# A change to a kernel

A Trainium2 kernel in raw Bass. Each change is traced through the code before it is run; then its result is given, and at the end why.

## The inputs

The reference program's inputs, by name, type and shape:

~~~text
x: float32 [64, 32, 512]
itok_B_3_7: int32 [64]
itok_B_2_6: int32 [64]
L0_cond_weight: float32 [8, 512, 512]
L0_ffn_gate: float32 [8, 16]
L0_ffn_kernel: float32 [512, 512]
L0_ffn_bias: float32 [512]
L0_ffn_lora_A: float32 [16, 32, 512]
L0_ffn_lora_B: float32 [16, 512, 32]
L0_ffn_lora_A_shared: float32 [32, 512]
L0_ffn_lora_B_shared: float32 [512, 32]
L1_cond_W_gate: float32 [1376, 512]
L1_cond_W_up: float32 [1376, 512]
L1_cond_W_down: float32 [512, 1376]
L1_cond_A_gate: float32 [1, 16, 16, 512]
L1_cond_B_gate: float32 [1, 16, 1376, 16]
L1_cond_A_up: float32 [1, 16, 16, 512]
L1_cond_B_up: float32 [1, 16, 1376, 16]
L1_cond_A_down: float32 [1, 16, 16, 1376]
L1_cond_B_down: float32 [1, 16, 512, 16]
L1_ffn_W: float32 [512, 512]
L1_ffn_b: float32 [512]
L1_ffn_A: float32 [64, 512]
L1_ffn_B: float32 [512, 64]
L1_ffn_gate_w: float32 [4, 512]
L1_ffn_gate_b: float32 [4]
~~~

## The kernel

This version passes the check below. Parts that the changes do not touch are left out, as marked.

~~~python
from contextlib import ExitStack
import numpy as np
import concourse.bass as bass
from concourse import mybir
F32 = mybir.dt.float32
F32R = mybir.dt.float32r
I32 = mybir.dt.int32
U32 = mybir.dt.uint32
ACT = mybir.ActivationFunctionType
ALU = mybir.AluOpType
AX = mybir.AxisListType
P = 128
ITEMS, ITEM_T, D = 64, 32, 512
TOKENS = ITEMS * ITEM_T
C = D // P
N_COND = 8
GROUPS, N_LORA, RANK0 = 8, 16, 32
BI = 4
BT = BI * ITEM_T
NBLK = (ITEMS + N_COND * (BI - 1)) // BI
SLOTS = NBLK * BI
# ... lines 22 to 27 left out
RMAX = RANKS[-1]
NR = len(RANKS)
RS = RMAX + NR
LINKS = 9 + NR
TB = 512
NTB = TOKENS // TB
# ... lines 34 to 36 left out
RING = 4
AHEAD = 3
# ... lines 39 to 44 left out
HALF = P // 2
# ... lines 46 to 62 left out
def constants():
# ... lines 64 to 85 left out
    slot = p % HALF // RANK1
# ... lines 87 to 95 left out
def two_layers(nc, a, out):
    with ExitStack() as ctx:
        base = -(-nc.sbuf_base // LINE) * LINE
        top = {"at": base}
        def sb(name, shape, dt, at=None):
            size = 4 * int(np.prod(shape[1:]))
            if at is None:
                at = top["at"]
                top["at"] = at + -(-size // 32) * 32
            return nc.alloc_sbuf_tensor_at(name, list(shape), dt, offset=at)
        def pair(name, shape, at=None):
# ... lines 107 to 128 left out
        xs_hi = sb("xs_t_hi", [P, AHEAD, C, BI, ITEM_T], F32R, at=xt_at)
        xs_lo = sb("xs_t_lo", [P, AHEAD, C, BI, ITEM_T], F32R, at=xt_at + AHEAD * 4 * D)
# ... lines 131 to 137 left out
        h0 = sb("h0", [P, RING, D], F32)
# ... lines 139 to 185 left out
        w_raw = sb("cond_w_raw", [P, N_COND, C * D], F32)
# ... lines 187 to 190 left out
        ids0 = sb("ids0", [ITEMS, 1], I32)
# ... lines 192 to 197 left out
        w_order = sb("w_order", [1, N_COND], I32)
# ... lines 199 to 226 left out
        onehot = sb("onehot", [ITEMS, N_COND], F32)
        over = sb("over", [ITEMS, N_COND, ITEMS // BI], F32)
        nblk = sb("nblk", [ITEMS, N_COND], F32)
        earlier = sb("earlier_n", [ITEMS, N_COND, N_COND], F32)
        start = sb("start", [ITEMS, N_COND], F32)
        place = sb("place", [ITEMS, N_COND], F32)
        own = sb("own", [ITEMS, N_COND], F32)
        sel_g = sb("sel_g", [P, AHEAD, BI], F32)
# ... lines 235 to 240 stand in the diff
        empty = sb("empty", [P, SLOTS], F32)
        dummy = sb("dummy_s", [P, SLOTS], F32)
        item_s = sb("item_s", [P, SLOTS], F32)
        sel_s = sb("sel_s", [P, NBLK, BI], F32)
        row_s = sb("row_s", [P, NBLK], F32)
        key = sb("key", [ITEMS, N_COND], F32)
        ahead = sb("ahead", [ITEMS, N_COND, N_COND], F32)
        w_slot = sb("w_slot", [ITEMS, N_COND], F32)
        own_w = sb("own_w", [ITEMS, N_COND], F32)
        item_w = sb("item_w", [ITEMS, 1], F32)
        at_slot = sb("at_slot", [1, N_COND, N_COND], F32)
# ... lines 252 to 304 left out
        idx_down = sb("idx_down", [P, NTB, NF], U32)
        assert top["at"] <= w_end
        psD = psum("psD", [P, 4, TB])
        psT = psum("psT", [P, TB])
        psG = psum("psG", [P, TB])
        psU = psum("psU", [P, TB])
        psX = psum("psX", [P, TB])
# ... lines 312 to 317 stand in the diff
        X1 = ((first_hi, first_lo),) + ((x1_hi, x1_lo),) * (NTB - 1)
        def cst(name, rows=P):
            return const[0:rows, CONST_AT[name]:CONST_AT[name] + CONST_W[name]]
        def sixteen(rows=P):
            return [rows, NBIN, N_ADP]
        h0_dram = nc.dram_tensor("h0_scratch", [TOKENS + SLOTS * ITEM_T, D], F32, kind="Internal").ap()
# ... lines 324 to 331 stand in the diff
            w_hi_s w_lo_s xs_hi xs_lo c_ps c_out0 c_out1 c_st0 c_st1 c_st2 c_st3 c_far0 c_far1 c_far2 c_far3
            wf_hi_s wf_lo_s
            h0_in0 h0_in1 h0t_ps h0t_hi h0t_lo ae_s be_s ae_l be_l t0_ps t0_m t0_hi t0_lo x1_ps x1_f x1_hi_s x1_lo_s
            fix_in at_ps at_hi_s at_lo_s tg_ps tg_m tg_hi_s tg_lo_s bd_hi_s bd_lo_s
            gu_in dn_in ab_in0 ab_in1 ad_in0 ad_in1 gu_hi_s gu_lo_s bu_hi_s bu_lo_s dn_hi_s dn_lo_s
# ... lines 337 to 339 left out
        S = {n: sem(n) for n in names}
# ... lines 341 to 345 left out
        def last(fc, before=0):
# ... lines 347 to 356 left out
        def item_cols(eng, b):
            _, at = nc.values_load_multi_w_load_instructions(item_at[0:1, b * BI:b * BI + BI], engines=[eng.engine],
                                                             min_val=0, max_val=TOKENS - ITEM_T)
            return at
        def block_cols(eng, t, part=range(TB // BT)):
            cols = []
            for q in part:
                b = TB // BT * t + q
                _, at = nc.values_load_multi_w_load_instructions(item1_at[0:1, b * BI:b * BI + BI], engines=[eng.engine],
                                                                 min_val=0, max_val=TOKENS - ITEM_T)
# ... lines 367 to 384 left out
        def spot(b):
            return (h0_far if is_far(b) else h0)[:, b % RING, :]
# ... lines 387 to 400 left out
        def tokens_of(t):
            return slice(t * TB, t * TB + TB)
        @block.sync
        def _(sp):
            sp.dma_start(ids0[:], a["ids0"]).then_inc(S["ids0_in"], 16)
            for k in range(3):
                sp.dma_start(sh[k * RANK0:k * RANK0 + RANK0], a["shared"]).then_inc(S["shared_in"], 16)
            def load_x(t):
                sp.dma_start(x_all[:, :, tokens_of(t)], a["x_t"][t].rearrange("p (c n) -> p c n", c=C)
                             ).then_inc(S["x_all_in"], 16)
            load_x(0)
            load_x(1)
            def load_w(k):
                e = sp.value_load(w_order[0:1, k:k + 1], min_val=0, max_val=N_COND - 1)
# ... lines 415 to 431 stand in the diff
                    load_w(k)
                if k == 4:
                    sp.dma_start(kraw[:], a["kern"]).then_inc(S["kraw_in"], 16)
                    sp.dma_start(gate_v[:], a["gate"]).then_inc(S["gate_in"], 16)
            sp.dma_start(const[:, CONST_EARLY:], a["const"][:, CONST_EARLY:]).then_inc(S["small_in"], 16)
            sp.dma_start(bias[:], a["bias"]).then_inc(S["small_in"], 16)
            wide = slice(CONST_AT["adapter_no"], CONST_SORT)
# ... lines 439 to 450 left out
            def load_gu(fc, n):
                sp.wait_ge(S["gu_hi_s"], n)
                sp.wait_ge(S["gu_lo_s"], n)
                sp.dma_start(gu_raw[:], a["gu"][bass.ds(fc, 1), :, :].rearrange("f p n -> (f p) n")
# ... lines 455 to 460 left out
            def load_second():
                sp.wait_ge(S["x1_f"], C * NTB)
                sp.wait_ge(S["idx_tab_ready"], 4)
                sp.wait_ge(S["mask1_ready"], 1)
# ... lines 465 to 468 left out
            def body(t):
                def load(fc, j, par):
# ... lines 471 to 475 left out
                    sp.dma_start(dn_raw[:], a["dn"][bass.ds(fc, 1), :, :].rearrange("f p n -> (f p) n")
# ... lines 477 to 490 left out
        def _(pool):
            def low(dst, x, hi, s):
                pool.tensor_tensor(dst, x, hi, ALU.subtract).then_inc(s, 1)
# ... lines 494 to 505 stand in the diff
                scatter(b)
            multiplied(pool)
            pool.wait_ge(S["idx_tab_ready"], 4)
            def fixed(t):
# ... lines 510 to 512 left out
                for k, dst in enumerate((fix_a, fix_b)):
                    for g in range(NGT):
                        pool.indirect_dma_start(dst[:, g, :], None, fix_rows,
                                                bass.IndirectOffsetOnAxis(idx_fix[:, NGT * t + g, k:k + 1], 0)
                                                ).then_inc(S["fix_in"], 16)
            def rows(t, fc):
                par = fc % 2
                for g in range(NGT):
                    pool.indirect_dma_start(ab[:, par, g, :], None, a["ab"],
                                            bass.IndirectOffsetOnAxis(idx_tab[:, NGT * t + g, fc:fc + 1], 0)
                                            ).then_inc(S[f"ab_in{par}"], 16)
                pool.indirect_dma_start(ad_raw[:, par, :], None, a_rows,
                                        bass.IndirectOffsetOnAxis(idx_down[:, t, fc:fc + 1], 0)
# ... lines 526 to 555 left out
        def _(act):
            def high(dst, x, s, n=1):
                act.activation(dst, x, ACT.Copy).then_inc(s, n)
            act.dma_start(const[0:ITEMS, 0:CONST_SORT], a["const"][0:ITEMS, 0:CONST_SORT]).then_inc(S["const_in"], 16)
            act.dma_start(ids1[:], a["ids1"]).then_inc(S["ids1_in"], 16)
            act.dma_start(const[:, CONST_SORT:CONST_EARLY], a["const"][:, CONST_SORT:CONST_EARLY]
                          ).then_inc(S["ends_in"], 16)
            act.wait_ge(S["shared_in"], 48)
            high(sh_r[:], sh[:], S["sh_hi_s"])
            def folded(c):
                act.wait_ge(S["kern_ps"], c + 1)
                act.activation(kfold[:, c, :], psD[:, c, :], ACT.Copy).then_inc(S["kfold_s"], 1)
            def high_w(e):
                act.wait_ge(S[f"w_in{e}"], 16)
# ... lines 570 to 577 stand in the diff
                act.wait_ge(S["c_ps"], b - AHEAD + 1)
                for j in range(BI):
                    high(xs_hi[:, b % AHEAD, :, j, :], x_all[:, :, bass.ds(at[j], ITEM_T)], S["xs_hi"])
            def evacuate(b):
                act.wait_ge(S["c_ps"], b + 1)
# ... lines 583 to 601 stand in the diff
                    evacuate(b)
                if b + AHEAD < NBLK:
                    high_xs(b + AHEAD)
                if b in SPLIT_AT:
                    high_w(SPLIT_AT[b])
                if b == NBLK - 4:
                    act.wait_ge(S["lora_a_in"], 16)
                    multiplied(act, 16)
                    high(la_hi[:], lora_a[:], S["la_hi_s"])
                if b == NBLK - 2:
                    act.wait_ge(S["gsel_f"], 1)
                    high(g_hi[:], gsel[:], S["g_hi_s"])
            multiplied(act)
            act.wait_ge(S["lora_b_in"], 16)
            high(lb_hi[:], lora_b[:], S["lb_hi_s"])
            for j in range(2):
                act.wait_ge(S["aeff_ps"], j + 1)
                act.activation(a_eff[:, 2 * j:2 * j + 2, :],
                               (psG if j == 0 else psU)[:].rearrange("p (c n) -> p c n", c=2), ACT.Copy
                               ).then_inc(S["aeff_done"], 1)
            act.wait_ge(S["aeff_done"], 2)
            high(ae[:, :, 0:R2], ae_of(0), S["ae_s"])
            def high_kern(o):
                at = slice(o * P, o * P + P)
# ... lines 626 to 657 left out
            for t in range(NTB):
# ... lines 659 to 661 left out
                if t == 3:
                    act.wait_ge(S["item1_ready"], 1)
# ... lines 664 to 701 left out
            def body(t):
                taken, placed = [], []
                def step(fc, j, par):
# ... lines 705 to 722 left out
                    act.activation(silu[:], psG[:], ACT.Silu).then_inc(S["silu_s"], 1)
# ... lines 724 to 759 left out
            for t in range(NTB):
# ... lines 761 to 763 left out
                act.activation(scores[0:RMAX, :], psX[0:RMAX, :], ACT.Copy).then_inc(S["r_sb"], 1)
# ... lines 765 to 767 left out
                high(r64_hi[:], r64[:], S["xa_hi"])
# ... lines 769 to 771 left out
        def _(dve):
            def low(dst, x, hi, s):
                dve.tensor_tensor(dst, x, hi, ALU.subtract).then_inc(s, 1)
            done = [0]
            def then(ins):
                done[0] += 1
                ins.then_inc(S["sort_v"], 1)
                dve.wait_ge(S["sort_v"], done[0])
            def both(one, other):
                done[0] += 1
                one.then_inc(S["sort_v"], 1)
                then(other)
            dve.wait_ge(S["ids0_in"], 16)
            then(dve.tensor_copy(ids0f[:], ids0[:]))
            dve.wait_ge(S["const_in"], 16)
# ... lines 787 to 793 stand in the diff
                                   ALU.is_gt))
            then(dve.tensor_reduce(nblk[:], over[:], AX.X, ALU.add))
            then(dve.scalar_tensor_tensor(out=key[:], in0=nblk[:], scalar=-1.0, in1=cst("adapter_eighth", ITEMS),
# ... lines 797 to 830 stand in the diff
            for k in range(2):
# ... lines 832 to 837 stand in the diff
            dve.tensor_scalar(onehot1[:], cst("adapter_no", ITEMS), adapter1[:], None, ALU.is_equal
                              ).then_inc(S["onehot1_s"], 1)
            across = [P, NBIN, N_ADP]
            def keep_counts():
                dve.wait_ge(S["count1_ps"], 1)
                both(dve.tensor_copy(rank1[:], psU[0:ITEMS, 0:N_ADP]),
                     dve.tensor_copy(count1[:], psU[:, N_ADP:2 * N_ADP]))
            def count_bins():
                then(dve.tensor_tensor(tri[:], cst("adapter_no").unsqueeze(1).broadcast_to(across),
                                       cst("adapter_no").unsqueeze(2).broadcast_to(across), ALU.is_le))
                then(dve.tensor_scalar(miss[:, 1], count1[:], float(-BI), 0.0, ALU.add, ALU.max))
                then(dve.scalar_tensor_tensor(out=miss[:, 0], in0=miss[:, 1], scalar=float(BI), in1=count1[:],
                                              op0=ALU.add, op1=ALU.subtract))
                for k in range(2):
                    then(dve.tensor_tensor(pre[:, k], miss[:, k].unsqueeze(1).broadcast_to(across), tri[:], ALU.mult))
                then(dve.tensor_reduce(upto[:], pre[:], AX.X, ALU.add))
            def fill_bins():
                both(dve.tensor_tensor(below[:], upto[:], miss[:], ALU.subtract),
                     dve.tensor_tensor(far[:], upto[:, 0].unsqueeze(1).broadcast_to(across),
                                       upto[:, 1].unsqueeze(2).broadcast_to(across), ALU.is_lt))
                then(dve.scalar_tensor_tensor(out=cand[:], in0=far[:], scalar=FAR,
                                              in1=upto[:, 0].unsqueeze(1).broadcast_to(across),
# ... lines 860 to 894 left out
            def place_items():
# ... lines 896 to 901 left out
                then(dve.tensor_scalar(perm1[:], cst("slot_no", ITEMS)[:, 0:ITEMS], pos1[:], None, ALU.is_equal))
                dve.tensor_scalar(perm1_f[:], perm1[:], is_fill[:], None, ALU.mult).then_inc(S["perm1_s"], 1)
            def item_places():
                dve.wait_ge(S["pos1_ps"], 1)
                dve.tensor_scalar(item1_at[:], psX[0:1, 0:ITEMS], float(ITEM_T), None, ALU.mult
                                  ).then_inc(S["item1_ready"], 1)
                then(dve.tensor_tensor(slot1[:], psX[:, ITEMS:2 * ITEMS], cst("half_slot"), ALU.add))
                dve.tensor_scalar(mask1[:], slot1[:], cst("slot_of_row"), 0.5, ALU.is_equal, ALU.mult
                                  ).then_inc(S["mask1_ready"], 1)
            def gather_rows():
                then(dve.tensor_scalar(row_f[:], filler[:], float(N_ADP - 1), None, ALU.min))
                then(dve.tensor_tensor(row_b[:], row_f[:], cst("fill_row"), ALU.mult))
                then(dve.tensor_tensor(row_g[:], row_b[:], cst("own_row"), ALU.add))
                then(dve.tensor_reduce(idx_base[:], row_g[:].rearrange("p (g k) -> p g k", k=2), AX.X, ALU.add))
                dve.tensor_tensor(idx_tab[:], idx_base[:].unsqueeze(2).broadcast_to([P, GROUPS, NF]),
                                  cst("chunk_row").unsqueeze(1).broadcast_to([P, GROUPS, NF]), ALU.add
                                  ).then_inc(S["idx_tab_ready"], 1)
                dve.scalar_tensor_tensor(out=idx_fix[:], in0=idx_base[:].unsqueeze(2).broadcast_to([P, GROUPS, 2]),
                                         scalar=3.0, in1=cst("fix_row").unsqueeze(1).broadcast_to([P, GROUPS, 2]),
                                         op0=ALU.mult, op1=ALU.add).then_inc(S["idx_tab_ready"], 1)
                dve.wait_ge(S["idx_tab_ready"], 2)
                by_pair = idx_tab[:].rearrange("p (t g) f -> p t g f", g=NGT)
                for g, r in enumerate((slice(0, HALF), slice(HALF, P))):
# ... lines 925 to 932 stand in the diff
                                       cst("quadrant").unsqueeze(1).broadcast_to([P, NBLK, BI]), ALU.mult))
                then(dve.tensor_reduce(row_s[:], sel_s[:], AX.X, ALU.add))
                dve.tensor_scalar(idx_s[:], row_s[:], float(ITEM_T), cst("row_in_item"), ALU.mult, ALU.add
                                  ).then_inc(S["idx_ready"], 1)
# ... lines 937 to 942 stand in the diff
                dve.tensor_tensor(flat[1], X_BANK[b][:], flat[0], ALU.subtract).then_inc(S["xs_lo"], BI)
            def low_xs(b):
                at = item_cols(dve, b)
                for j in range(BI):
                    dve.wait_ge(S["xs_hi"], BI * b + j + 1)
                    low(xs_lo[:, b % AHEAD, :, j, :], x_all[:, :, bass.ds(at[j], ITEM_T)],
                        xs_hi[:, b % AHEAD, :, j, :], S["xs_lo"])
# ... lines 950 to 952 left out
                dve.tensor_copy(spot(b), psD[:, b % 4, :]).then_inc(S["c_out1"], 1)
            def low_w0(c):
                dve.wait_ge(S["w_hi_s"], c + 1)
# ... lines 956 to 968 stand in the diff
                if b + AHEAD < NBLK:
                    low_xs(b + AHEAD)
                if b in SPLIT_AT:
# ... lines 972 to 977 left out
                if b == NBLK - AHEAD:
                    dve.wait_ge(S["gate_in"], 16)
                    dve.tensor_tensor(gsel[:].rearrange("p k (g r) -> p (k g) r", r=RANK0),
                                      cst("delta").unsqueeze(1).broadcast_to([P, 4 * GROUPS, RANK0]),
                                      gate_v[:].rearrange("p k g -> p (k g)").unsqueeze(2)
                                      .broadcast_to([P, 4 * GROUPS, RANK0]), ALU.mult).then_inc(S["gsel_f"], 1)
                if b == NBLK - AHEAD + 1:
# ... lines 985 to 1012 left out
            def first_layer(t):
# ... lines 1014 to 1019 left out
                dve.tensor_tensor(r64_a[:], psX[:], cst("group_mask"), ALU.mult).then_inc(S["t0_m"], 1)
# ... lines 1021 to 1053 left out
            def low_first(k):
                half = slice(2 * k, 2 * k + 2)
                dve.wait_ge(S["x1_f"], C * (NTB - 1) + 2 * k + 2)
                for j, col in enumerate(taken):
                    i = j * ITEM_T
                    dve.wait_ge(S["x1_hi_s"], TB // ITEM_T * k + j + 1)
# ... lines 1060 to 1071 left out
            def low_x1(t, at):
                for j, col in enumerate(at):
                    i = j * ITEM_T
                    dve.wait_ge(S["x1_hi_s"], TB // ITEM_T * (t + 1) + j + 1)
                    low(x1_lo[:, :, i:i + ITEM_T], x_all[:, :, bass.ds(col, ITEM_T)], x1_hi[:, :, i:i + ITEM_T],
                        S["x1_lo_s"])
            def masked(dst, ps, r, t, s):
                items = TB // ITEM_T
                dve.tensor_tensor(dst.rearrange("p (i n) -> p i n", n=ITEM_T), ps.rearrange("p (i n) -> p i n", n=ITEM_T),
                                  mask1[r, t * items:t * items + items].unsqueeze(2)
                                  .broadcast_to([r.stop - r.start, items, ITEM_T]), ALU.mult).then_inc(s, 1)
# ... lines 1083 to 1103 left out
            dve.wait_ge(S["mask1_ready"], 1)
# ... lines 1105 to 1215 left out
        def _(pe):
            ident = cst("ident")
# ... lines 1218 to 1228 left out
            def both(hi, lo, *ix):
                return hi[ix], lo[ix]
            al = slice(None)
            pe.wait_ge(S["const_in"], 16)
# ... lines 1233 to 1246 stand in the diff
                      ).then_inc(S["sel1_ps"], 1)
            pe.wait_ge(S["sh_lo_s"], 2)
            for c in range(C):
                pe.matmul(psD[:, c, :], sh_r[:, 0, c * P:c * P + P], sh_r[:, 1, :], start=True, stop=True
                          ).then_inc(S["kern_ps"], 1)
            pe.wait_ge(S["onehot1_s"], 1)
            pe.matmul(psU[0:ITEMS, 0:N_ADP], cst("before", ITEMS), onehot1[:], start=True, stop=True)
            pe.matmul(psU[:, N_ADP:2 * N_ADP], cst("ones", ITEMS), onehot1[:], start=True, stop=True
                      ).then_inc(S["count1_ps"], 1)
            def warm(ps, n):
                for _ in range(n):
# ... lines 1258 to 1268 stand in the diff
                if b == 0:
                    pass
                elif b < W_EVERY * N_COND:
                    count = value(pe, e + C)
                    alone(pe)
# ... lines 1274 to 1280 stand in the diff
                    evacuated(pe, b - 4)
                ps = psD[:, b % 4, :]
# ... lines 1283 to 1288 stand in the diff
                    pe.matmul(ps, xl, w[0], start=False, stop=False)
                    mm = pe.matmul(ps, xh, w[1], start=False, stop=c == C - 1)
                    if b == 0 and c == 1:
                        turn_x(1)
# ... lines 1293 to 1300 stand in the diff
                if b == 0:
                    turn_x(2)
                e = after
            pe.wait_ge(S["g_lo_s"], 1)
            pe.wait_ge(S["la_lo_s"], 1)
            for c in range(C):
                ps = (psG, psU)[c // 2][:, (c % 2) * 256:(c % 2) * 256 + 256]
                for k in range(4):
                    mm = product(ps, both(la_hi, la_lo, al, k, slice(c * P, c * P + P)),
                                 both(g_hi, g_lo, al, k, al), k == 0, k == 3)
                if c % 2:
                    mm.then_inc(S["aeff_ps"], 1)
# ... lines 1313 to 1315 left out
            def two_blocks_b(j):
                for k in range(4):
                    mm = product(psD[:, j, :], both(g_hi, g_lo, al, k, slice(j * P, j * P + P)),
                                 both(lb_hi, lb_lo, al, k, al), k == 0, k == 3)
                mm.then_inc(S["beff_ps"], 1)
            two_blocks_b(0)
            pe.wait_ge(S["aeff_done"], 2)
            def turn_h0(t):
                pe.wait_ge(S[f"h0_in{t % 2}"], 16 * (t // 2 + 1))
                pe.wait_ge(S["t0_m"], t)
                if t == 3:
                    pe.wait_ge(S["item1_ready"], 1)
                    pe.wait_ge(S["mask1_ready"], 1)
                for c in range(C):
                    for s in range(SUB):
                        mm = pe.transpose(H0_BANK[c][:, s * P:s * P + P], TOK[t % 2][:, s, c * P:c * P + P], ident)
                    mm.then_inc(S["h0t_ps"], 1)
            turn_h0(0)
            two_blocks_b(1)
            def first_layer(t):
# ... lines 1336 to 1351 left out
                for c in range(C):
                    pe.wait_ge(S["h0t_lo"], C * t + c + 1)
                    pe.matmul(psX[:], ae[:, c, :], hi[:, c, :], start=c == 0, stop=False, skip_group_check=True)
                    mm = pe.matmul(psX[0:R2], ae[:, c, 0:R2], lo[:, c, :], start=False, stop=c == C - 1,
                                   skip_group_check=True)
                mm.then_inc(S["t0_ps"], 1)
                kern(0)
                if t == 2:
                    pe.wait_ge(S["t0_m"], t + 1)
                    pe.wait_ge(S["perm1_s"], 1)
                    pe.matmul(psX[:, 0:ITEMS], cst("item_no", ITEMS), perm1[:], start=True, stop=True)
                    pe.matmul(psX[:, ITEMS:2 * ITEMS], cst("ones", ITEMS), perm1_f[:], start=True, stop=True
                              ).then_inc(S["pos1_ps"], 1)
# ... lines 1365 to 1379 left out
            def turn_a(t):
# ... lines 1381 to 1383 left out
                for g in range(NGT):
                    for c in range(C):
                        mm = pe.transpose(A_BANK[g][:, c * P:c * P + P], fix_a[:, g, c * P:c * P + P], ident)
                    mm.then_inc(S["at_ps"], 1)
            for t in range(NTB):
                first_layer(t)
            def ranks(t):
# ... lines 1391 to 1394 left out
                for k in range(1 if t else 2):
                    for g in range(NGT):
                        cols = slice(g * GT, g * GT + GT)
                        pe.wait_ge(S["x1_lo_s"], items * (t + 1 if t else k) + GI * (g + 1))
                        for c in range(C) if t else range(2 * k, 2 * k + 2):
                            mm = product(psX[:, cols], both(at_hi, at_lo, al, g, slice(c * P, c * P + P)),
                                         both(*X1[t], al, c, cols), g == 0 and c == 0, c == C - 1)
                mm.then_inc(S["tg_ps"], 1)
            ranks(0)
            def body(t):
                def down(par, n, opens, closes):
# ... lines 1406 to 1408 left out
                    for g in range(NGT):
                        cols = slice(g * GT, g * GT + GT)
                        mm = stacked(psT[:, cols], ad[:, par, g * P:g * P + P], act_hi[:, par, cols],
                                     act_lo[:, par, cols], opens and g == 0, closes)
                    mm.then_inc(S["td_ps"], 1)
                    pe.wait_ge(S["dn_lo_s"], n)
                    for o in range(C):
                        mm = product(psD[:, o, :], both(dn_hi, dn_lo, al, par, slice(o * P, o * P + P)),
                                     both(act_hi, act_lo, al, par, al), opens, False)
                    mm.then_inc(S["dn_ps"], 1)
                def step(fc, j, par):
                    n = NF * t + fc
                    first = isinstance(fc, int) and fc == 0
                    def turn_down():
# ... lines 1423 to 1426 left out
                        pe.transpose(psX[:, 0:P], ad_raw[:, par, :], ident).then_inc(S["ad_ps"], 1)
# ... lines 1428 to 1445 left out
                    for k, (ps, s) in enumerate(((psG, "gate_ps"), (psU, "up_ps"))):
                        for g in range(NGT):
                            cols = slice(g * GT, g * GT + GT)
                            mm = stacked(ps[:, cols], bu[:, par, g, k * P:k * P + P], tg_hi[:, k, cols],
                                         tg_lo[:, k, cols], False, True)
                        mm.then_inc(S[s], 1)
                    if isinstance(fc, int) and fc == 1:
                        pe.wait_ge(S["td_m"], t)
                        pe.wait_ge(S["h_out0"], TB // ITEM_T * t)
                        pe.wait_ge(S["h_out1"], TB // ITEM_T * t)
# ... lines 1456 to 1467 left out
                for o in range(C):
                    for g in range(NGT):
                        cols = slice(g * GT, g * GT + GT)
                        at = slice(o * P, o * P + P)
                        mm = two(psD[:, o, cols], bd_hi[:, g, at], bd_lo[:, g, at], td_hi[:, cols], td_lo[:, cols])
                    mm.then_inc(S["h_ps"], 1)
            for t in range(NTB):
                body(t)
            def routed(t):
                hi, lo = HT2[t % 2]
                pe.wait_ge(S["r_sb"], 2 * t)
                for c in range(C):
                    pe.wait_ge(S["h_lo_s"], C * t + c + 1)
                    mm = product(psX[0:RS, :], both(ra_hi, ra_lo, al, c, al), both(hi, lo, al, c, al),
                                 c == 0, c == C - 1)
                mm.then_inc(S["r_ps"], 1)
            def second_layer(t):
                hi, lo = HT2[t % 2]
                def linear(o, part=range(C)):
                    if t:
                        pe.wait_ge(S["out_v"], C * (t - 1) + o + 1)
                    for c in part:
                        mm = product(psD[:, o, :], both(wf_hi, wf_lo, al, c, slice(o * P, o * P + P)),
                                     both(hi, lo, al, c, al), c == 0, False)
                    return mm
                def turn_scores():
                    pe.wait_ge(S["r_sb"], 2 * t + 1)
                    for s in range(SUB):
                        mm = pe.transpose(psG[:, s * NR:(s + 1) * NR], scores[RMAX:RS, s * P:(s + 1) * P],
                                          ident[RMAX:RS, RMAX:RS])
                    mm.then_inc(S["sc_ps"], 1)
                def turn_mask():
                    pe.wait_ge(S["mexp_s"], NR * (t + 1))
                    pe.wait_ge(S["xa_m"], 2 * t)
                    for s in range(SUB):
                        pe.transpose(psU[0:RMAX, s * P:(s + 1) * P], mexp[:, s, :], ident).then_inc(S["mask_ps"], 1)
# ... lines 1504 to 1594 left out
~~~

## The check

Each version is built for the chip and then run in the instruction-level simulator with its race detector on. The run must end, and the outputs must be finite and agree with the reference within bounds. A version can fail by a data race, a semaphore race, a deadlock, NaN or inf, wrong values, a read of memory that it has not written, or a refusal by the build. The simulator fills memory that was never written with NaN and refuses most reads of bytes that still belong to an earlier tile. The race detector takes semaphore waits and drains, with what follows from them, as order. Queue order serves between TensorE's matmuls and transposes, except in the row-tile case below; on another engine it does not order a compute instruction's write after an earlier compute instruction's read, whatever the distance. It also counts as data races, when nothing orders them, two engines on one PSUM bank and 32-partition quadrant, reads included; two matmuls from different row tiles of one tiling mode into one bank and quadrant; and two Pool instructions in which different Q7 cores both read or both write the same 16 partitions, the cores being counted from each operand's start partition. A wait on an engine's compute instruction covers its earlier compute instructions. Most reads of SBUF or PSUM bytes last written under another tensor's name are refused, padding included.

## Change 1, to the kernel above

~~~diff
--- before.py
+++ after.py
@@ -235,6 +235,8 @@
         row_x = sb("row_x", [P, AHEAD], F32)
         idx_x = sb("idx_x", [P, AHEAD], U32)
         sent = sb("sent", [P, AHEAD], U32)
+        idx_none = sb("idx_none", [2, 1], U32)
+        ids_none = sb("ids_none", [2, 1], I32)
         slot = sb("slot", [ITEMS, 1], F32)
         perm = sb("perm", [ITEMS, SLOTS], F32)
         item_g = sb("item_g", [P, SLOTS], F32)
@@ -312,6 +314,7 @@
         H0_BANK = (psX, psT, psG, psU)
         A_BANK = (psG, psU)
         X_BANK = (psX, psG, psT)
+        FIRST_BANK = (psX, psT)
         HT0 = ((ht0_hi, ht0_lo), (ht1_hi, ht1_lo))
         HT2 = ((hta_hi, hta_lo), (htb_hi, htb_lo))
         TOK = (tok0, tok1)
@@ -324,8 +327,8 @@
         fix_rows = a["fix"].rearrange("n (k d) -> (n k) d", k=3)
         a_rows = a["ab"].rearrange("n (k d) -> (n k) d", k=3)
         names = """ids0_in const_in ends_in shared_in idx_x_ready xg_sent xg_in0 xg_in1 xg_in2 xg_ps gate_in small_in ids1_in lora_a_in lora_b_in kraw_in late_in
-            w_in0 w_in1 w_in2 w_in3 w_in4 w_in5 w_in6 w_in7
-            ids_f sort_v perm_s item_w_s sort_ps1 sort_ps2 sort_ps3 order_ready item_ready blk_ready idx_ready
+            w_first0 w_first1 w_in1 w_in2 w_in3 w_in4 w_in5 w_in6 w_in7
+            none_in ids_f sort_v perm_s item_w_s sort_ps order_ready item_ready blk_ready idx_ready
             ids1_f sel1_ps onehot1_s count1_ps perm1_s pos1_ps item1_ready mask1_ready idx_tab_ready x_all_in
             gsel_f sh_hi_s g_hi_s la_hi_s la_lo_s lb_hi_s lb_lo_s sh_lo_s g_lo_s
             kern_ps kfold_s kern_f kern_hi kern_lo aeff_ps beff_ps aeff_done beff_even beff_odd
@@ -415,17 +418,22 @@
                 sp.dma_start(w_raw[:, k, :], a["cond_w"][bass.ds(e, 1), :, :].rearrange("e p n -> (e p) n")
                              ).then_inc(S[f"w_in{k}"], 16)
             sp.wait_ge(S["order_ready"], 1)
-            load_w(0)
-            sp.wait_ge(S["xg_sent"], 1)
+            e0 = sp.value_load(w_order[0:1, 0:1], min_val=0, max_val=N_COND - 1)
+            for k in range(2):
+                at = slice(2 * k * D, 2 * k * D + 2 * D)
+                sp.dma_start(w_raw[:, 0, at], a["cond_w"][bass.ds(e0, 1), :, at].rearrange("e p n -> (e p) n")
+                             ).then_inc(S[f"w_first{k}"], 16)
+            sp.wait_ge(S["xg_sent"], 2)
             load_x(2)
             load_x(3)
+            sp.wait_ge(S["x_all_in"], 16 * NTB - 8)
+            load_w(1)
             sp.wait_ge(S["x_all_in"], 16 * NTB)
-            load_w(1)
             load_w(2)
             sp.wait_ge(S["kern_ps"], C)
             sp.wait_ge(S["blk_ready"], 1)
             sp.wait_ge(S["idx_ready"], 1)
-            sp.wait_ge(S["xg_ps"], AHEAD)
+            sp.wait_ge(S["xg_ps"], AHEAD + 1)
             for b, k in SPLIT_AT.items():
                 if k > 2:
                     multiplied(sp, b - 4)
@@ -494,12 +502,17 @@
             def scatter(b):
                 pool.indirect_dma_start(h0_dram, bass.IndirectOffsetOnAxis(idx_s[:, b:b + 1], 0), spot(b), None
                                         ).then_inc(stored(b), 16)
+            pool.memset(idx_none[:], 0).then_inc(S["xg_sent"], 1)
+            pool.wait_ge(S["xg_sent"], 1)
+            pool.indirect_dma_start(ids_none[:], None, a["ids0"], bass.IndirectOffsetOnAxis(idx_none[:], 0)
+                                    ).then_inc(S["none_in"], 16)
             pool.wait_ge(S["idx_x_ready"], 1)
             for b in range(AHEAD):
                 pool.indirect_dma_start(h0[:, b, :], None, a["x"], bass.IndirectOffsetOnAxis(idx_x[:, b:b + 1], 0)
                                         ).then_inc(S[f"xg_in{b}"], 16)
                 if b == 1:
                     pool.tensor_copy(sent[:], idx_x[:]).then_inc(S["xg_sent"], 1)
+            pool.wait_ge(S["none_in"], 16)
             pool.wait_ge(S["idx_ready"], 1)
             for b in range(NBLK):
                 evacuated(pool, b)
@@ -570,8 +583,12 @@
                 if e == N_COND - 1:
                     far_free(act)
                 high(w_hi[:, e, :], w_raw[:, e, :], S["w_hi_s"])
+            def high_first_x(k):
+                act.wait_ge(S["xg_ps"], k + 1)
+                high(xs_hi[:, 0, 2 * k:2 * k + 2].rearrange("p c j n -> p (c j n)"), FIRST_BANK[k][:, 0:2 * P],
+                     S["xs_hi"], BI // 2)
             def high_xg(b):
-                act.wait_ge(S["xg_ps"], b + 1)
+                act.wait_ge(S["xg_ps"], b + 2)
                 high(xs_hi[:, b].rearrange("p c j n -> p (c j n)"), X_BANK[b][:], S["xs_hi"], BI)
             def high_xs(b):
                 at = item_cols(act, b)
@@ -583,19 +600,20 @@
                 spot_free(act, b)
                 act.activation(spot(b), psD[:, b % 4, :], ACT.Copy).then_inc(S["c_out0"], 1)
             def high_w0(c):
+                act.wait_ge(S[f"w_first{c // 2}"], 16)
                 high(w_hi[:, 0, c * D:c * D + D], w_raw[:, 0, c * D:c * D + D], S["w_hi_s"])
             folded(0)
-            folded(1)
-            act.wait_ge(S["w_in0"], 16)
             high_w0(0)
-            high_xg(0)
+            high_first_x(0)
+            high_first_x(1)
             for c in range(1, C):
                 high_w0(c)
+            folded(1)
+            high_xg(1)
             folded(2)
-            high_xg(1)
             folded(3)
             high_xg(2)
-            act.wait_ge(S["item_ready"], 1)
+            act.wait_ge(S["item_ready"], 3)
             act.wait_ge(S["x_all_in"], 16 * NTB)
             for b in range(NBLK):
                 if b % 2 == 0:
@@ -787,7 +805,7 @@
             dve.tensor_scalar(onehot[:], cst("adapter_no", ITEMS)[:, 0:N_COND], ids0f[:], None, ALU.is_equal
                               ).then_inc(S["ids_f"], 1)
             square = [ITEMS, N_COND, N_COND]
-            dve.wait_ge(S["sort_ps1"], 1)
+            dve.wait_ge(S["sort_ps"], 1)
             then(dve.tensor_tensor(over[:], psX[0:ITEMS, N_COND:2 * N_COND].unsqueeze(2)
                                    .broadcast_to([ITEMS, N_COND, ITEMS // BI]),
                                    cst("fours", ITEMS).unsqueeze(1).broadcast_to([ITEMS, N_COND, ITEMS // BI]),
@@ -797,34 +815,35 @@
                                           op0=ALU.mult, op1=ALU.add))
             then(dve.tensor_tensor(ahead[:], key[:].unsqueeze(1).broadcast_to(square),
                                    key[:].unsqueeze(2).broadcast_to(square), ALU.is_lt))
-            both(dve.tensor_tensor(earlier[:], nblk[:].unsqueeze(1).broadcast_to(square), ahead[:], ALU.mult),
-                 dve.tensor_reduce(w_slot[:], ahead[:], AX.X, ALU.add))
+            then(dve.tensor_tensor(earlier[:], nblk[:].unsqueeze(1).broadcast_to(square), ahead[:], ALU.mult))
+            then(dve.tensor_reduce(start[:], earlier[:], AX.X, ALU.add))
+            then(dve.scalar_tensor_tensor(out=place[:], in0=start[:], scalar=float(BI), in1=psX[0:ITEMS, 0:N_COND],
+                                          op0=ALU.mult, op1=ALU.add))
+            then(dve.tensor_tensor(own[:], place[:], onehot[:], ALU.mult))
+            then(dve.tensor_reduce(slot[:], own[:], AX.X, ALU.add))
+            dve.tensor_scalar(perm[:], cst("slot_no", ITEMS), slot[:], None, ALU.is_equal).then_inc(S["perm_s"], 1)
             square[0] = 1
-            both(dve.tensor_reduce(start[:], earlier[:], AX.X, ALU.add),
-                 dve.tensor_tensor(at_slot[:], w_slot[0:1].unsqueeze(1).broadcast_to(square),
+            then(dve.tensor_reduce(w_slot[:], ahead[:], AX.X, ALU.add))
+            then(dve.tensor_tensor(at_slot[:], w_slot[0:1].unsqueeze(1).broadcast_to(square),
                                    cst("adapter_no", 1)[:, 0:N_COND].unsqueeze(2).broadcast_to(square), ALU.is_equal))
-            both(dve.scalar_tensor_tensor(out=place[:], in0=start[:], scalar=float(BI), in1=psX[0:ITEMS, 0:N_COND],
-                                          op0=ALU.mult, op1=ALU.add),
+            dve.wait_ge(S["ends_in"], 16)
+            dve.wait_ge(S["sort_ps"], 2)
+            both(dve.tensor_tensor(sel_g[:], psX[:, ITEMS:ITEMS + AHEAD * BI].rearrange("p (b j) -> p b j", j=BI),
+                                   cst("quadrant").unsqueeze(1).broadcast_to([P, AHEAD, BI]), ALU.mult),
                  dve.tensor_tensor(order_n[:], at_slot[:],
                                    cst("adapter_no", 1)[:, 0:N_COND].unsqueeze(1).broadcast_to(square), ALU.mult))
-            both(dve.tensor_tensor(own[:], place[:], onehot[:], ALU.mult),
+            both(dve.tensor_reduce(row_x[:], sel_g[:], AX.X, ALU.add),
                  dve.tensor_reduce(order_f[:], order_n[:], AX.X, ALU.add))
-            then(dve.tensor_reduce(slot[:], own[:], AX.X, ALU.add))
+            dve.tensor_scalar(idx_x[:], row_x[:], float(ITEM_T), cst("row_in_item"), ALU.mult, ALU.add
+                              ).then_inc(S["idx_x_ready"], 1)
             dve.tensor_copy(w_order[:], order_f[:]).then_inc(S["order_ready"], 1)
-            dve.tensor_scalar(perm[:], cst("slot_no", ITEMS), slot[:], None, ALU.is_equal).then_inc(S["perm_s"], 1)
             then(dve.scalar_tensor_tensor(out=own_w[:], in0=w_slot[:], scalar=float(1 - N_COND), in1=onehot[:],
                                           op0=ALU.add, op1=ALU.mult))
             dve.tensor_reduce(item_w[:], own_w[:], AX.X, ALU.add).then_inc(S["item_w_s"], 1)
             dve.wait_ge(S["ids1_in"], 16)
             dve.tensor_copy(ids1f[:], ids1[:]).then_inc(S["ids1_f"], 1)
-            dve.wait_ge(S["ends_in"], 16)
-            dve.wait_ge(S["sort_ps2"], 1)
-            then(dve.tensor_tensor(sel_g[:], psT[:, 0:AHEAD * BI].rearrange("p (b j) -> p b j", j=BI),
-                                   cst("quadrant").unsqueeze(1).broadcast_to([P, AHEAD, BI]), ALU.mult))
-            then(dve.tensor_reduce(row_x[:], sel_g[:], AX.X, ALU.add))
-            dve.tensor_scalar(idx_x[:], row_x[:], float(ITEM_T), cst("row_in_item"), ALU.mult, ALU.add
-                              ).then_inc(S["idx_x_ready"], 1)
-            dve.wait_ge(S["sort_ps3"], 1)
+            dve.wait_ge(S["sort_ps"], 3)
+            dve.wait_ge(S["sort_ps"], 4)
             dve.tensor_scalar(blk_w[:], psG[0:1, 0:SLOTS], float(N_COND - 1), None, ALU.add
                               ).then_inc(S["blk_ready"], 1)
             dve.wait_ge(S["sh_hi_s"], 1)
@@ -832,6 +851,10 @@
                 r = slice((2 - k) * RANK0, (3 - k) * RANK0)
                 low(sh_r[r, k, :], sh[r, k, :], sh_r[r, k, :], S["sh_lo_s"])
             dve.tensor_scalar(item_at[:], psT[0:1, 0:SLOTS], float(ITEM_T), None, ALU.mult).then_inc(S["item_ready"], 1)
+            dve.tensor_copy(item_g[:], psT[:, 0:SLOTS]).then_inc(S["item_ready"], 1)
+            dve.tensor_scalar(empty[:], psT[:, SLOTS:2 * SLOTS], -1.0, 1.0, ALU.mult, ALU.add
+                              ).then_inc(S["item_ready"], 1)
+            dve.wait_ge(S["item_ready"], 3)
             dve.wait_ge(S["sel1_ps"], 1)
             then(dve.tensor_tensor(sel1[:], psU[0:ITEMS, 2 * N_ADP:2 * N_ADP + GROUPS], cst("own_group", ITEMS), ALU.mult))
             then(dve.tensor_reduce(adapter1[:], sel1[:], AX.X, ALU.add))
@@ -925,8 +948,6 @@
                     dve.tensor_scalar(idx_down[r], by_pair[r, :, g, :], 3.0, None, ALU.mult
                                       ).then_inc(S["idx_tab_ready"], 1)
             def scatter_rows():
-                then(dve.tensor_copy(item_g[:], psT[:, 0:SLOTS]))
-                then(dve.tensor_scalar(empty[:], psT[:, SLOTS:2 * SLOTS], -1.0, 1.0, ALU.mult, ALU.add))
                 then(dve.tensor_tensor(dummy[:], empty[:], cst("dummy"), ALU.mult))
                 then(dve.tensor_tensor(item_s[:], item_g[:], dummy[:], ALU.add))
                 then(dve.tensor_tensor(sel_s[:], item_s[:].rearrange("p (b j) -> p b j", j=BI),
@@ -937,6 +958,11 @@
             def low_w(e):
                 dve.wait_ge(S["w_hi_s"], split_w(e))
                 low(w_lo[:, e, :], w_raw[:, e, :], w_hi[:, e, :], S["w_lo_s"])
+            def low_first_x(k):
+                dve.wait_ge(S["xs_hi"], BI // 2 * (k + 1))
+                flat = [v[:, 0, 2 * k:2 * k + 2].rearrange("p c j n -> p (c j n)") for v in (xs_hi, xs_lo)]
+                dve.tensor_tensor(flat[1], FIRST_BANK[k][:, 0:2 * P], flat[0], ALU.subtract
+                                  ).then_inc(S["xs_lo"], BI // 2)
             def low_xg(b):
                 dve.wait_ge(S["xs_hi"], BI * (b + 1))
                 flat = [v[:, b].rearrange("p c j n -> p (c j n)") for v in (xs_hi, xs_lo)]
@@ -956,13 +982,13 @@
                 low(w_lo[:, 0, c * D:c * D + D], w_raw[:, 0, c * D:c * D + D], w_hi[:, 0, c * D:c * D + D], S["w_lo_s"])
             scatter_rows()
             low_w0(0)
-            low_xg(0)
+            low_first_x(0)
+            low_first_x(1)
             for c in range(1, C):
                 low_w0(c)
             low_xg(1)
             low_xg(2)
             keep_counts()
-            dve.wait_ge(S["item_ready"], 1)
             for b in range(NBLK):
                 if b % 2:
                     evacuate(b)
@@ -1233,14 +1259,16 @@
             pe.wait_ge(S["ids_f"], 1)
             pe.matmul(psX[0:ITEMS, 0:N_COND], cst("before", ITEMS), onehot[:], start=True, stop=True)
             pe.matmul(psX[0:ITEMS, N_COND:2 * N_COND], cst("ones", ITEMS)[:, 0:ITEMS], onehot[:],
-                      start=True, stop=True).then_inc(S["sort_ps1"], 1)
+                      start=True, stop=True).then_inc(S["sort_ps"], 1)
             pe.wait_ge(S["perm_s"], 1)
+            pe.matmul(psX[:, ITEMS:ITEMS + AHEAD * BI], cst("item_no", ITEMS), perm[:, 0:AHEAD * BI],
+                      start=True, stop=True).then_inc(S["sort_ps"], 1)
             pe.matmul(psT[:, 0:SLOTS], cst("item_no", ITEMS), perm[:], start=True, stop=True)
             pe.matmul(psT[:, SLOTS:2 * SLOTS], cst("ones", ITEMS), perm[:], start=True, stop=True
-                      ).then_inc(S["sort_ps2"], 1)
+                      ).then_inc(S["sort_ps"], 1)
             pe.wait_ge(S["item_w_s"], 1)
             pe.matmul(psG[0:1, 0:SLOTS], item_w[:], perm[:], start=True, stop=True
-                      ).then_inc(S["sort_ps3"], 1)
+                      ).then_inc(S["sort_ps"], 1)
             pe.wait_ge(S["ends_in"], 16)
             pe.wait_ge(S["ids1_f"], 1)
             pe.matmul(psU[0:ITEMS, 2 * N_ADP:2 * N_ADP + GROUPS], cst("heads"), ids1f[:], start=True, stop=True
@@ -1258,11 +1286,17 @@
                     pe.matmul(ps, ident, ident, start=True, stop=True)
             def turn_x(b):
                 pe.wait_ge(S[f"xg_in{b}"], 16)
-                if b == 2:
-                    pe.wait_ge(S["idx_ready"], 1)
                 for c in range(C):
                     mm = pe.transpose(X_BANK[b][:, c * P:c * P + P], h0[:, b, c * P:c * P + P], ident)
                 mm.then_inc(S["xg_ps"], 1)
+            def turn_first():
+                pe.wait_ge(S["xg_in0"], 16)
+                pe.wait_ge(S["item_ready"], 3)
+                for k in range(2):
+                    for c in range(2):
+                        at = (2 * k + c) * P
+                        mm = pe.transpose(FIRST_BANK[k][:, c * P:c * P + P], h0[:, 0, at:at + P], ident)
+                    mm.then_inc(S["xg_ps"], 1)
             def adapter(b):
                 return pe.value_load(blk_w[0:1, b * BI:b * BI + 1], min_val=0, max_val=N_COND - 1)
             def cond(b, e):
@@ -1274,7 +1308,7 @@
                     pe.wait_ge(S["w_lo_s"], count)
                 else:
                     pe.wait_ge(S["w_lo_s"], split_w(N_COND - 1))
-                pe.wait_ge(S["xs_lo"], BI * (b + 1))
+                pe.wait_ge(S["xs_lo"], BI * (b + 1) if b else BI // 2)
                 if b < C:
                     pe.wait_ge(S["kfold_s"], b + 1)
                 else:
@@ -1283,6 +1317,8 @@
                 for c in range(C):
                     if b == 0:
                         pe.wait_ge(S["w_lo_s"], c + 1)
+                    if b == 0 and c == 2:
+                        pe.wait_ge(S["xs_lo"], BI)
                     w = [v[:, bass.ds(e, 1), c * D:(c + 1) * D].rearrange("p e n -> p (e n)") for v in (w_hi, w_lo)]
                     xh, xl = (v[:, b % AHEAD, c].rearrange("p j n -> p (j n)") for v in (xs_hi, xs_lo))
                     pe.matmul(ps, xh, w[0], start=c == 0, stop=False)
@@ -1293,8 +1329,9 @@
                 mm.then_inc(S["c_ps"], 1)
             pe.wait_ge(S["blk_ready"], 1)
             e = adapter(0)
-            turn_x(0)
-            warm(psG[:, 0:P], 3)
+            warm(psG[:, 0:P], 2)
+            turn_first()
+            warm(psG[:, 0:P], 1)
             for b in range(NBLK):
                 after = adapter(b + 1) if b + 1 < NBLK else None
                 cond(b, e)
~~~

### Trace

1. Hunks in order.
   - SBUF gains `idx_none` and `ids_none`, [2,1] each. `FIRST_BANK = (psX, psT)` is a new alias.
   - Names: `w_in0` becomes `w_first0/1`, `sort_ps1..3` become `sort_ps`, and `none_in` is added.
   - SP: w slot 0 is loaded in two halves; `xg_sent` is awaited at 2; a wait at `16 * NTB - 8` precedes `load_w(1)`; `xg_ps` is awaited at AHEAD + 1.
   - Pool: a memset and a small indirect gather come first, with a wait on `none_in`.
   - ACT: `high_first_x`, thresholds b + 2, `folded` moved, `item_ready` awaited at 3.
   - DVE: sort reordered, `sel_g` read from psX, `item_g`/`empty` moved earlier, `low_first_x` added.
   - PE: an extra psX matmul, `turn_first`, split `xs_lo` waits.

2. Does the semaphore list grow past its limit? It adds `w_first0`, `w_first1`, `none_in` and `sort_ps`, four names. It drops `w_in0`, `sort_ps1`, `sort_ps2` and `sort_ps3`, also four. The net is zero. `S[f"w_in{e}"]` is otherwise used by `load_w(1)`, `load_w(2)`, later k above 2, and `high_w(e)` for split slots; `load_w(0)` is gone. The values of `SPLIT_AT` are left out.

3. SBUF grows by two columns of 4 bytes, each rounded to 32 bytes: 64 bytes. The total cannot be formed from the printed lines.

4. Pool startup. `pool.memset(idx_none[:], 0)` raises `xg_sent` to 1 and Pool waits for 1, so the index bytes are written before the gather. The gather reads rows 0 and 0 of `a["ids0"]`, which has ITEMS rows; a source may repeat. Destination rows are distinct. `none_in` reaches 16 and Pool waits before any scatter. `ids_none` is never read. The copy into `sent` raises `xg_sent` to 2, which SP awaits. Both increments come from Pool, the second after the first was awaited, so neither value is ambiguous.

5. Weight halves. k=0 gives columns 0:1024 and k=1 gives 1024:2048 of C*D = 2048. `high_w0(c)` awaits `w_first{c // 2}`: c=0,1 use the first half, c=2,3 the second. DVE's `low_w0` reads the same `w_raw` after `w_hi_s` reaches c + 1, an order that passes through ACT's wait. Nothing is read unwritten.

6. The wait `16 * NTB - 8`. TOKENS = 2048, TB = 512, NTB = 4, so the value is 56. Four x loads add 16 each. The Trainium skill says in its DMA page that a DMA's 16 comes from engines finishing separately and that an intermediate value does not tell which bytes landed. Can 56 be met in different ways? In whole DMA increments three give 48, so all four are needed whatever their order. In single engine counts, several subsets reach 56. What follows it is only `load_w(1)`, which reads `cond_w` and writes `w_raw[:, 1, :]`, not x. The next line still awaits 64, and ACT awaits 64 before reading `x_all`. No data hangs on the partial count. Whether the detector objects to the value itself is the open risk.

7. Sort on psX. PE writes columns 0:16 and raises `sort_ps` to 1. DVE reads them for `over` and `place`, then computes `perm` and raises `perm_s`. PE awaits it before writing psX[:, 64:76], and that wait covers the earlier DVE reads. Between `perm` and `sort_ps` 2, DVE touches only SBUF (`w_slot`, `at_slot`), so no bank conflict. After 2, PE writes psT and then psG while DVE reads psX: different banks. `perm[:, 0:12]` matches AHEAD*BI = 12.

8. DVE chains. `ahead` precedes `w_slot`; `square[0] = 1` comes after `ahead` and `earlier` used the full shape, and before `at_slot`. `both(sel_g, order_n)` then `both(row_x, order_f)` each end with a wait for both increments, so `idx_x` and `w_order` read finished inputs. `ends_in` is awaited before `quadrant`. `blk_w` reads psG after `sort_ps` 4, which PE raises after `item_w_s`, issued by DVE earlier. No circular wait.

9. psT reuse. `item_at`, `item_g` and `empty` read psT and raise `item_ready` to 1, 2, 3, after `sort_ps` 3. `turn_first` awaits 3 before transposing into psX and psT; that also covers the `sel_g` read of psX. `scatter_rows` now reads only SBUF copies, behind DVE's own wait at 3. The deleted `idx_ready` wait protected those psT reads and is replaced. DVE's deleted wait before the loop is also covered there.

10. Is psT free when `turn_x(2)` overwrites it? It runs after the c loop of b=0. At c=2 PE awaited `xs_lo` >= 4, so `low_first_x(1)` has read psT, itself after ACT's read through `xs_hi` >= 4. That one is closed by the new `if b == 0 and c == 2` wait.

11. Counts. `xg_ps`: `turn_first` gives 1, 2; `turn_x(1)` 3; `turn_x(2)` 4. ACT awaits 1, 2, then b + 2 = 3 and 4; SP awaits 4. `xs_hi`: 2, 4, 8, 12; DVE awaits 2, 4, 8, 12. `xs_lo`: 2, 4, 8, 12; `cond(0)` awaits 2 then 4, and `cond(1)` awaits 8. The slice `xs_hi[:, 0, 2k:2k+2]` flattens to 2*4*32 = 256, matching `0:2 * P`.

12. psG: the warm matmuls and `turn_x(1)` are PE alone after `blk_ready`; ACT reads it at `xg_ps` 3. `psX` and `psT` are each read by ACT, then by DVE behind `xs_hi`.

13. Deadlock through the moved `folded(1)`? `cond(0)` needs `kfold_s` 1, `w_lo_s` 1..4 and `xs_lo` 4. ACT supplies `high_w0(0)`, both first-x halves and `high_w0(1..3)` before `folded(1)`. `turn_x(1)` sits at c=1, before ACT's `high_xg(1)`. `cond(1)` needs `kfold_s` 2, issued before `high_xg(1)`. ACT's `high_xg(2)` needs `xg_ps` 4, which PE gives after `cond(0)`. The chain ends. DVE's order (`low_w0(0)`, both `low_first_x`, then the rest) mirrors it.

14. h0 slots: `spot(0)` is overwritten only after `c_ps` 1, behind `turn_first` on PE; slot 2 after `c_ps` 3, behind `turn_x(2)`. Which tensors alias the sort temporaries is in omitted lines.

15. Weighing: no data fault appears in the printed lines. The riskiest new access is the transpose into psT, closed by `pe.wait_ge(S["item_ready"], 3)` and, for its reuse, by the c == 2 wait. The remaining doubt is the detector's view of 56 (a semaphore race). The forecast is a pass.

Verdict before the run: it passes the check (chance of passing: 68 in 100).

### Result

The version failed with a semaphore race.

~~~text
SemaphoreRace: SP (I-256) waits for semaphore $145 x_all_in >= 56, which can be met part-way through SP (I-229) (incremented it to 16), SP (I-230) (incremented it to 32), SP (I-252) (incremented it to 48), SP (I-253) (incremented it to 64): on hardware the wait may pass before all of it has landed.
~~~

## Trying a fix

Step 6 found it: SP (I-256) awaits `x_all_in` >= 56, from `16 * NTB - 8`, while four 16-count loads are in flight. 48 would be equally ambiguous. Only 64 is unambiguous without another semaphore, so `load_w(1)` belongs behind the existing full wait.

~~~diff
--- before.py
+++ after.py
@@ -427,7 +427,6 @@
             load_x(2)
             load_x(3)
-            sp.wait_ge(S["x_all_in"], 16 * NTB - 8)
+            sp.wait_ge(S["x_all_in"], 16 * NTB)
             load_w(1)
-            sp.wait_ge(S["x_all_in"], 16 * NTB)
             load_w(2)
             sp.wait_ge(S["kern_ps"], C)
~~~

The partial count disappears, and 64 needs every increment of all four x loads, so nothing can meet it part-way. No count, allocation or name changes; `load_w(1)` keeps its own semaphore, and the x loads depend on no weight load, so no cycle arises. The split first weight, the split first x block and the reordered sort stay. What remains is a second fault hidden by the first, most likely through tensors aliased in left-out lines. A pass is likely. Chance of passing: 88 in 100.

The patched version passed the check.

The run confirms that the partial threshold was the fault and that the full wait cures it; the patched version was not run on a chip. It takes back one part of the change, the start of `load_w(1)` before the last x load has ended. "Only 64 is unambiguous" holds with all four loads issued: a wait for 48 placed before `load_x(3)` would be unambiguous too. The hunks were not tested singly.

## Why change 1 failed

The deciding rule is in the Trainium skill's DMA page: only the full count means that all data landed. Before the change, `load_w(1)` stood behind the wait for `16 * NTB`, the full total of the four loads.

Only the checker objects here. Behind the partial wait stands a load that reads `cond_w` and writes `w_raw[:, 1, :]`, not x. An early pass only starts a weight load sooner. That is not run on a chip.

The trace in hindsight. Step 6 had the fault and did not decide on it. It noted that "several subsets reach 56", answered that "No data hangs on the partial count", and left the detector's view as "the open risk". The check's own failure list includes a semaphore race, and the question there is whether different increments can meet the wait, not whether a reader suffers. The increments of 16 in `load_x` against `16 * NTB - 8` showed it before the run.

The same step says "In whole DMA increments three give 48, so all four are needed whatever their order". That is true, since three loads give 48 at most, but it does not make the four complete: counts land singly, and at 14 from each load none of the four is complete at 56.

Step 15 named the fault and ranked it a remaining doubt below a pass. Step 4's treatment of `xg_sent` holds: its second increment follows a wait on the first.

To carry over. When a change waits on a semaphore shared by several DMAs, check that the value is the full total of the DMAs it is meant to count, and that every increment it does not count is ordered after the wait or after the counted ones; a threshold that stops inside one DMA's 16 is a semaphore race even if nothing behind it reads the data.
